# Output-projection schedule in the attention loop, and the shared-bank hand-over between groups

A Trainium2 kernel in raw Bass, reviewed for correctness before it was run.

## The reference

~~~python
import numpy as np
import jax
import jax.numpy as jnp
def _softmax(x, axis=-1):
    return jax.nn.softmax(x, axis=axis)
def _gelu(x):
    return jax.nn.gelu(x, approximate=True)
def _silu(x):
    return jax.nn.silu(x)
def _sigmoid(x):
    return jax.nn.sigmoid(x)
def _layernorm(x, axis=-1, eps=1e-05):
    m = jnp.mean(x, axis=axis, keepdims=True)
    v = jnp.var(x, axis=axis, keepdims=True)
    return (x - m) / jnp.sqrt(v + eps)
def _scatter_add(tgt, idx, src, axis=0):
    return tgt.at[idx].add(src)
def _segment_sum(src, seg, n):
    return jax.ops.segment_sum(src, seg, n)
kernel_name = 'mk_prb_d1_jaxref_r8_89fa24'
def setup_inputs(seed: int=0):
    np.random.seed(seed)
    _w = jnp.asarray
    def _L0_attn_setup():
        import jax, jax.numpy as jnp
        import numpy as np
        H = 32
        G = 8
        D = 128
        HID = 512
        THETA = 10000.0
        def _rope(x, pos):
            half = D // 2
            inv_freq = 1.0 / THETA ** (jnp.arange(0, half, dtype=jnp.float32) / half)
            ang = pos[:, None].astype(jnp.float32) * inv_freq[None, :]
            cos = jnp.cos(ang)[None, None]
            sin = jnp.sin(ang)[None, None]
            x1, x2 = (x[..., :half], x[..., half:])
            return jnp.concatenate([x1 * cos - x2 * sin, x1 * sin + x2 * cos], axis=-1)
        key = jax.random.key(seed)
        ks = jax.random.split(key, 9)
        s = 0.02
        return {'hidden_states': jax.random.normal(ks[0], (1, 256, HID), jnp.float32), 'Wq': jax.random.normal(ks[1], (HID, H * D), jnp.float32) * s, 'bq': jnp.zeros((H * D,), jnp.float32), 'Wk': jax.random.normal(ks[2], (HID, G * D), jnp.float32) * s, 'bk': jnp.zeros((G * D,), jnp.float32), 'Wv': jax.random.normal(ks[3], (HID, G * D), jnp.float32) * s, 'bv': jnp.zeros((G * D,), jnp.float32), 'Wo': jax.random.normal(ks[4], (H * D, HID), jnp.float32) * s, 'bo': jnp.zeros((HID,), jnp.float32)}
    _L0_attn_in = _L0_attn_setup()
    def _L0_ffn_setup():
        import jax, jax.numpy as jnp
        import numpy as np
        MAX_THRESHOLD = 1.0 / 8.0
        SCALING = 32.0 / 16.0
        key = jax.random.key(seed)
        ks = jax.random.split(key, 8)
        B_, S, D, O, E, R = (4, 256, 512, 512, 8, 16)
        sd = 1.0 / np.sqrt(D)
        return {'x': jax.random.normal(ks[0], (B_, S, D), jnp.float32), 'W_base': jax.random.normal(ks[1], (O, D), jnp.float32) * sd, 'b_base': jax.random.normal(ks[2], (O,), jnp.float32) * 0.01, 'W_gate': jax.random.normal(ks[3], (E, D), jnp.float32) * sd, 'W_thr': jax.random.normal(ks[4], (1, D), jnp.float32) * sd, 'b_thr': jax.random.normal(ks[5], (1,), jnp.float32) * 0.01, 'A': jax.random.normal(ks[6], (E, R, D), jnp.float32) * sd, 'B': jax.random.normal(ks[7], (O,), jnp.float32)[None, :, None] * jnp.zeros((E, O, R), jnp.float32) + jax.random.normal(jax.random.fold_in(key, 7), (E, O, R), jnp.float32) * (1.0 / np.sqrt(R))}
    _L0_ffn_in = _L0_ffn_setup()
    _d = {'L0_attn_hidden_states': _L0_attn_in['hidden_states'], 'L0_attn_Wq': _L0_attn_in['Wq'], 'L0_attn_bq': _L0_attn_in['bq'], 'L0_attn_Wk': _L0_attn_in['Wk'], 'L0_attn_bk': _L0_attn_in['bk'], 'L0_attn_Wv': _L0_attn_in['Wv'], 'L0_attn_bv': _L0_attn_in['bv'], 'L0_attn_Wo': _L0_attn_in['Wo'], 'L0_attn_bo': _L0_attn_in['bo'], 'L0_ffn_W_base': _L0_ffn_in['W_base'], 'L0_ffn_b_base': _L0_ffn_in['b_base'], 'L0_ffn_W_gate': _L0_ffn_in['W_gate'], 'L0_ffn_W_thr': _L0_ffn_in['W_thr'], 'L0_ffn_b_thr': _L0_ffn_in['b_thr'], 'L0_ffn_A': _L0_ffn_in['A'], 'L0_ffn_B': _L0_ffn_in['B']}
    _x0 = _d['L0_attn_hidden_states']
    _d['L0_attn_hidden_states'] = jax.random.normal(jax.random.fold_in(jax.random.key(seed), 1), (2, 1024, 512), dtype=_x0.dtype)
    del _x0
    return _d
def reference(L0_attn_hidden_states, L0_attn_Wq, L0_attn_bq, L0_attn_Wk, L0_attn_bk, L0_attn_Wv, L0_attn_bv, L0_attn_Wo, L0_attn_bo, L0_ffn_W_base, L0_ffn_b_base, L0_ffn_W_gate, L0_ffn_W_thr, L0_ffn_b_thr, L0_ffn_A, L0_ffn_B):
    def _L0_attn_ref(hidden_states, Wq, bq, Wk, bk, Wv, bv, Wo, bo):
        import jax, jax.numpy as jnp
        import numpy as np
        H = 32
        G = 8
        D = 128
        HID = 512
        THETA = 10000.0
        def _rope(x, pos):
            half = D // 2
            inv_freq = 1.0 / THETA ** (jnp.arange(0, half, dtype=jnp.float32) / half)
            ang = pos[:, None].astype(jnp.float32) * inv_freq[None, :]
            cos = jnp.cos(ang)[None, None]
            sin = jnp.sin(ang)[None, None]
            x1, x2 = (x[..., :half], x[..., half:])
            return jnp.concatenate([x1 * cos - x2 * sin, x1 * sin + x2 * cos], axis=-1)
        B, S, _ = hidden_states.shape
        R = H // G
        q = hidden_states @ Wq + bq
        k = hidden_states @ Wk + bk
        v = hidden_states @ Wv + bv
        q = q.reshape(B, S, H, D).transpose(0, 2, 1, 3)
        k = k.reshape(B, S, G, D).transpose(0, 2, 1, 3)
        v = v.reshape(B, S, G, D).transpose(0, 2, 1, 3)
        pos = jnp.arange(S)
        q = _rope(q, pos)
        k = _rope(k, pos)
        qg = q.reshape(B, G, R, S, D)
        scores = jnp.einsum('bgrsd,bgtd->bgrst', qg, k) / jnp.sqrt(jnp.float32(D))
        causal = jnp.tril(jnp.ones((S, S), dtype=bool))
        scores = jnp.where(causal[None, None, None], scores, jnp.finfo(scores.dtype).min)
        probs = jax.nn.softmax(scores, axis=-1)
        ctx = jnp.einsum('bgrst,bgtd->bgrsd', probs, v)
        ctx = ctx.reshape(B, H, S, D).transpose(0, 2, 1, 3).reshape(B, S, H * D)
        return ctx @ Wo + bo
    def _L0_ffn_ref(x, W_base, b_base, W_gate, W_thr, b_thr, A, B):
        import jax, jax.numpy as jnp
        import numpy as np
        MAX_THRESHOLD = 1.0 / 8.0
        SCALING = 32.0 / 16.0
        base = jnp.einsum('bsd,od->bso', x, W_base) + b_base
        D = x.shape[-1]
        xf = x.reshape(-1, D)
        gate_logits = jax.nn.softmax(xf @ W_gate.T, axis=-1)
        thresholds = jax.nn.sigmoid(xf @ W_thr.T + b_thr) * MAX_THRESHOLD
        adapted = gate_logits - thresholds
        selected = (adapted >= 0).astype(x.dtype)
        weights = adapted * selected
        wsum = jnp.sum(weights, axis=-1, keepdims=True)
        wsum = jnp.where(wsum == 0, jnp.ones_like(wsum), wsum)
        weights = weights / wsum
        h = jnp.einsum('nd,erd->ner', xf, A)
        moe = jnp.einsum('ner,ne,eor->no', h, weights, B) * SCALING
        out = base + moe.reshape(base.shape)
        return out
    x = L0_attn_hidden_states
    xn = _layernorm(x, axis=-1)
    x = x + _L0_attn_ref(xn, L0_attn_Wq, L0_attn_bq, L0_attn_Wk, L0_attn_bk, L0_attn_Wv, L0_attn_bv, L0_attn_Wo, L0_attn_bo) + _L0_ffn_ref(xn, L0_ffn_W_base, L0_ffn_b_base, L0_ffn_W_gate, L0_ffn_W_thr, L0_ffn_b_thr, L0_ffn_A, L0_ffn_B)
    return x
_drawn_inputs = setup_inputs
def setup_inputs(seed=0):
    import zlib
    import numpy as np
    out = dict(_drawn_inputs(seed))
    spreads = {'L0_attn_bq': (0.0, 0.8),
     'L0_attn_bk': (0.0, 0.8),
     'L0_attn_bv': (0.0, 0.1),
     'L0_attn_bo': (0.0, 0.1)}
    factors = {'L0_attn_Wq': 8.0, 'L0_attn_Wk': 8.0, 'L0_ffn_b_base': 8.0}
    for name, (base, spread) in spreads.items():
        noise = np.random.default_rng([zlib.crc32(name.encode()), seed]).standard_normal(out[name].shape)
        drawn = base * np.exp(spread * noise) if base else spread * noise
        out[name] = jnp.asarray(drawn.astype(out[name].dtype))
    for name, factor in factors.items():
        out[name] = (out[name] * factor).astype(out[name].dtype)
    return out
~~~

## The kernel before

This version passed the check below.

Parts that the change does not touch are left out, as marked.

~~~python
import concourse.bass as bass
from concourse import mybir
from contextlib import ExitStack
B, S, HID = 2, 1024, 512
H, GROUPS, D = 32, 8, 128
RH = H // GROUPS
E, R = 8, 16
P = 128
KT = HID // P
ST = S // P
CH = 512
TC = CH // P
SLOTS = TC + ST
LAG = 2
PART_LAG = 2
PROJ_SLOTS = ((1, 3), (1, 3), (1, 3), (0, 1, 3, 5))
OUT_SLOTS = ((0, 5, 7, 8, 9, 10), (9, 10), (0, 5, 7, 8, 9, 10), (7, 9))
NGATE = E * R + E + 2
NB = RH + 2
EPS = 1e-5
MAX_THR = 1.0 / 8.0
SCALING = 2.0
UNITS = 2 * RH + 2
PRE_UNITS = 4
def chunk_block(s):
    return (0, s) if s < TC else (1, s - TC)
def block_start(s):
    c, j = chunk_block(s)
    return max(j - TC * c, 0) * P
def score_tile(s):
    if s < 3:
        return False, TC + 1 + s
    if 7 <= s < 11:
        return True, s - 7
    if s == 11:
        return True, TC
    return None
def units_of(r, s, has_prev, has_next):
    found = []
    if r == 0 and s == 4:
        found.append(("vturn", 1))
    if (r < RH - 1 or has_next) and s in PROJ_SLOTS[r]:
        found.append(("proj", PRE_UNITS + 2 * r + PROJ_SLOTS[r].index(s)))
    if r == 1 and has_next and s in (5, 7):
        found.append(("vproj", 2 + s // 7))
    if r == RH - 1 and has_next and s == 10:
        found.append(("vturn", 2))
    if r >= 2 or has_prev:
        slots = OUT_SLOTS[r]
        if s in slots:
            found.append(("out", 0 if r >= 2 else -1,
                          (len(OUT_SLOTS[r - 1]) if r % 2 else 0) + slots.index(s)))
    return found
def proj_target(j):
    ahead, j = divmod(j, UNITS)
    if j < PRE_UNITS:
        return ("k", "q")[j % 2], j // 2, ahead * RH
    return "q", j % 2, (j - PRE_UNITS) // 2 + 1 + ahead * RH
def build(nc, x, wq, wk, wv, wo, bqkv, bo, wbase, bbase, wgate, bthr, badapt, tables, rinv_row, out):
    f32, f32r, bf16 = mybir.dt.float32, mybir.dt.float32r, mybir.dt.bfloat16
    ALU = mybir.AluOpType
    ACT = mybir.ActivationFunctionType
    AX = mybir.AxisListType
    ctx = ExitStack()
    with ctx:
        def sb(name, shape, dt=f32):
            return ctx.enter_context(nc.sbuf_tensor(name, shape, dt))
        def sem(name):
            return ctx.enter_context(nc.semaphore(name))
        HI, LO = 0, 1
        xnT = sb("xnT", [P, 2, KT, S], f32r)
        kT = sb("kT", [P, 2, S], f32r)
        qT = sb("qT", [P, 2, S], f32r)
        v = sb("v", [P, 2, ST, D], f32r)
        ctxT = sb("ctxT", [P, 2, RH, S], f32r)
        acc = sb("acc", [P, ST, HID])
        prob = sb("prob", [P, TC * CH + TC * S])
        probT = sb("probT", [P, LAG, 2, CH], f32r)
        wo_parts = sb("wo_parts", [P, 2, 2, 2, HID], f32r)
        wq_parts = sb("wq_parts", [P, 2, KT, D], f32r)
        wk_parts = sb("wk_parts", [P, 2, KT, D], f32r)
        wv_parts = sb("wv_parts", [P, 2, KT, D], f32r)
        wq_raw = sb("wq_raw", [P, KT, D])
        wk_raw = sb("wk_raw", [P, KT, D])
        wv_raw = sb("wv_raw", [P, KT, D])
        wo_raw = sb("wo_raw", [P, 2, HID])
        biased = sb("biased", [P, 2, CH])
        rotated = sb("rotated", [P, 2, CH])
        crossed = sb("crossed", [P, 2, CH])
        vT = sb("vT", [P, S])
        rinv_wide = sb("rinv_wide", [P, 2, CH])
        normed = sb("normed", [P, CH])
        cos_sin = sb("cos_sin", [P, 2, S])
        ident = sb("ident", [P, P])
        ident_b = sb("ident_b", [P, P], bf16)
        mask = sb("mask", [P, P])
        mask_b = sb("mask_b", [P, P], bf16)
        bias = sb("bias", [P, GROUPS * NB + 3])
        bias_now = sb("bias_now", [P, NB])
        neg_max = sb("neg_max", [P, ST])
        row_sum = sb("row_sum", [P, ST])
        rinv = sb("rinv", [P, ST])
        stats = sb("stats", [P, ST, 6])
        moments = sb("moments", [P, 6, ST])
        rstd = sb("rstd", [P, 4, ST])
        gate = sb("gate", [P, 6, E])
        thr = sb("thr", [P, 10])
        zero = sb("zero", [P, 1])
        neg_bthr = sb("neg_bthr", [P, 1])
        bthr_wide = sb("bthr_wide", [P, 1])
        def prob_tile(i):
            if i < TC:
                return prob[:, i * CH:(i + 1) * CH]
            at = TC * CH + (i - TC) * S
            return prob[:, at:at + S]
        ffn = ctxT[:, :, :, :].rearrange("p a r s -> p (a r s)")
        wb_parts = ffn[:, 0:2 * KT * HID].rearrange("p (a k n) -> p a k n", a=2, k=KT)
        at = 2 * KT * HID
        wg_parts = ffn[:, at:at + 2 * KT * NGATE].rearrange("p (a k n) -> p a k n", a=2, k=KT)
        at += 2 * KT * NGATE
        ba_parts = ffn[:, at:at + 2 * HID].rearrange("p (a n) -> p a n", a=2)
        gated_parts = v[:, :, 0, :]
        wb_raw = prob[:, 0:KT * HID].rearrange("p (k n) -> p k n", k=KT)
        at = KT * HID
        wg_raw = prob[:, at:at + KT * NGATE].rearrange("p (k n) -> p k n", k=KT)
        at += KT * NGATE
        ba_raw = prob[:, at:at + HID]
        at += HID
        bias_sum = prob[:, at:at + HID]
        bias_o = prob[:, at + HID:at + 2 * HID]
        at += 2 * HID
        xn = prob[:, at:at + 2 * HID].rearrange("p (a n) -> p a n", a=2)
        gated = vT[:, 0:2 * P].rearrange("p (a n) -> p a n", a=2)
        scores = ctx.enter_context(nc.psum_tensor("scores", [P, 4, CH], f32))
        turned = ctx.enter_context(nc.psum_tensor("turned", [P, LAG, CH], f32))
        attended = ctx.enter_context(nc.psum_tensor("attended", [P, CH], f32))
        shared = ctx.enter_context(nc.psum_tensor("shared", [P, CH], f32))
        def score_bank(i):
            if i < TC:
                return scores[:, i, :]
            b = 2 * (i % 2)
            return scores[:, b:b + 2, :].rearrange("p b n -> p (b n)")
        const_in = sem("const_in")
        const_ok = sem("const_ok")
        zero_ok = sem("zero_ok")
        x_in = [sem(f"x_in{i}") for i in range(2)]
        ffn_in = sem("ffn_in")
        ffn_split = sem("ffn_split")
        bias_ok = sem("bias_ok")
        bias_added = sem("bias_added")
        var_ready = sem("var_ready")
        rstd_ready = sem("rstd_ready")
        stat_step = sem("stat_step")
        sqrt_done = sem("sqrt_done")
        xn_ready = sem("xn_ready")
        x_turned = sem("x_turned")
        x_hi = sem("x_hi")
        x_lo = sem("x_lo")
        base_done = sem("base_done")
        gate_done = sem("gate_done")
        gate_max = sem("gate_max")
        gate_exp = sem("gate_exp")
        gate_step = sem("gate_step")
        weight_step = sem("weight_step")
        gated_ready = sem("gated_ready")
        gated_turned = sem("gated_turned")
        gated_hi = sem("gated_hi")
        gated_lo = sem("gated_lo")
        moe_done = sem("moe_done")
        ffn_added = sem("ffn_added")
        wq_in, wk_in, wv_in, wo_in = sem("wq_in"), sem("wk_in"), sem("wv_in"), sem("wo_in")
        wq_split, wk_split, wv_split, wo_split = (sem("wq_split"), sem("wk_split"),
                                                  sem("wv_split"), sem("wo_split"))
        scored = sem("scored")
        max_ready = sem("max_ready")
        exp_done = sem("exp_done")
        block_turned = sem("block_turned")
        block_hi = sem("block_hi")
        block_lo = sem("block_lo")
        block_used = sem("block_used")
        rinv_ready = sem("rinv_ready")
        rinv_out = sem("rinv_out")
        rinv_in = sem("rinv_in")
        ctx_normed = sem("ctx_normed")
        ctx_hi = sem("ctx_hi")
        ctx_lo = sem("ctx_lo")
        proj_done = sem("proj_done")
        proj_biased = sem("proj_biased")
        bias_moved = sem("bias_moved")
        proj_cos = sem("proj_cos")
        proj_sin = sem("proj_sin")
        proj_rotated = sem("proj_rotated")
        proj_hi = sem("proj_hi")
        proj_lo = sem("proj_lo")
        v_done = sem("v_done")
        v_biased = sem("v_biased")
        v_turned = sem("v_turned")
        v_hi = sem("v_hi")
        v_lo = sem("v_lo")
        out_done = sem("out_done")
        out_added = sem("out_added")
        stored = sem("stored")
# ... lines 203 to 217 left out
        def wait_shared_bank(eng, G, unit):
# ... lines 219 to 221 left out
            elif kind == "vproj":
                eng.wait_ge(v_biased, v_no(G, unit[1]) + 1)
            elif kind == "vturn":
                eng.wait_ge(v_lo, v_no(G, unit[1]) + 1)
            else:
                eng.wait_ge(out_added, out_no(G, unit[1], unit[2]) + 1)
        def wait_batch_stored(eng, b):
# ... lines 229 to 305 left out
        def _(pool):
# ... lines 307 to 314 left out
            def split_q(G, r):
                pool.wait_ge(wq_in, (head_no(G, r) + 1) * 16)
                ahead, r4 = divmod(r, RH)
                if r:
                    pool.wait_ge(proj_done, unit_no(G, UNITS * ahead + (2 + 2 * r4 if r4 else 0)))
                split(wq_parts[:, HI, :, :], wq_parts[:, LO, :, :], wq_raw[:, :, :],
                      wq_split, head_no(G, r) * 2)
# ... lines 322 to 348 left out
            def rotated_low(G, j):
                what, c, _ = proj_target(j)
                to = (qT if what == "q" else kT)[:, :, c * CH:(c + 1) * CH]
                pool.wait_ge(proj_hi, unit_no(G, j) + 1)
                pool.tensor_tensor(to[:, LO, :], rotated[:, j % 2, :], to[:, HI, :].bitcast(f32),
# ... lines 354 to 405 left out
        def _(act):
            def copy(to, source):
                return act.activation(to, source, ACT.Copy)
            def exponentials(G, r, i, first):
# ... lines 410 to 412 left out
                if not first:
                    act.wait_ge(block_turned, slot_no(G, r - 1, i if c == 0 else TC + i) + 1)
                    if i % TC == 0:
                        act.wait_ge(rinv_ready, chunk_no(G, r - 1, c) + 1)
# ... lines 417 to 425 left out
            def projected(G, j):
                what, _, r = proj_target(j)
                if j < PRE_UNITS:
                    column = bias[:, GROUPS * NB + (what == "k"):GROUPS * NB + 1 + (what == "k")]
                else:
                    column = bias_now[:, r - 1:r] if what == "q" else bias_now[:, RH:RH + 1]
                    act.wait_ge(bias_moved, G + 1)
                act.wait_ge(proj_done, unit_no(G, j) + 1)
# ... lines 434 to 438 left out
            def rotated_high(G, j):
                what, c, r = proj_target(j)
                to = (qT if what == "q" else kT)[:, HI, c * CH:(c + 1) * CH]
                act.wait_ge(proj_rotated, unit_no(G, j) + 1)
                if j >= PRE_UNITS:
                    i = TC - 1 if what == "q" and c == 0 else ST - 1
                    act.wait_ge(scored, tile_no(G, r - 1, i) + 1)
                copy(to, rotated[:, j % 2, :]).then_inc(proj_hi, 1)
            def v_projected(G, k):
                c = k % 2
                act.wait_ge(v_done, v_no(G, k) + 1)
                if k >= 2:
                    act.wait_ge(v_turned, v_no(G, k - 2) + 1)
                column = bias_now[:, RH + 1:RH + 2] if k >= 2 else bias[:, GROUPS * NB + 2:]
                act.activation(vT[:, c * CH:(c + 1) * CH], shared[:, :], ACT.Identity,
                               bias=column).then_inc(v_biased, 1)
# ... lines 455 to 468 left out
            def group(G, g, has_prev, has_next):
                for r in range(RH):
                    first = not r and not has_prev
                    for s in range(SLOTS):
# ... lines 473 to 484 left out
                        for u in units_of(r, s, has_prev, has_next):
                            if u[0] == "proj":
                                projected(G, u[1])
                            if u[0] == "vproj":
                                v_projected(G, u[1])
                            if u[0] == "vturn":
                                v_high(G, u[1], has_prev)
                        for u in units_of(r, s - PART_LAG, has_prev, has_next):
# ... lines 493 to 496 left out
            with act.Fori(0, B) as b:
# ... lines 498 to 503 left out
                for k in range(ST + 2):
                    T = b * ST + k
# ... lines 506 to 545 left out
        def _(dve):
# ... lines 547 to 585 left out
            def normalise(G, r, c, first=False):
                n = chunk_no(G, r, c)
                dve.wait_ge(block_used, slot_no(G, r, TC - 1 if c == 0 else SLOTS - 1) + 1)
                dve.wait_ge(rinv_in, (n + 1) * 16)
                if not first:
# ... lines 591 to 605 left out
            def group(G, has_prev, has_next):
                for r in range(RH):
                    first = not r and not has_prev
                    for s in range(SLOTS):
# ... lines 610 to 626 left out
                        for u in units_of(r, s, has_prev, has_next):
                            if u[0] == "vturn":
                                v_low(G, u[1])
                            if u[0] == "out":
                                if has_prev:
                                    add_out(G, u[1], u[2])
                                else:
                                    add_out_first(G, u[2])
            dve.wait_ge(const_in, 16 * 5)
# ... lines 636 to 639 left out
            with dve.Fori(0, B) as b:
# ... lines 641 to 676 left out
                            stat_step, b * 14 + (7 * h + 7))
                    chained(dve.tensor_tensor(rstd[:, 2, four], rstd[:, 2, four],
                                              rstd[:, 3, four], ALU.mult),
                            rstd_ready, b * 2 + (h + 1))
                def normalised(t):
                    T = b * ST + t
                    if t >= 2:
                        dve.wait_ge(x_turned, T - 1)
                    dve.tensor_scalar(xn[:, t % 2, :], acc[:, t, :], moments[:, 3, t:t + 1],
                                      rstd[:, 2, t:t + 1], ALU.subtract, ALU.mult)\
                       .then_inc(xn_ready, 1)
                def gating(t):
                    T = b * ST + t
                    bank = scores[:, 2 + t % 2, :]
                    def step(instruction, k):
                        chained(instruction, gate_step, T * 7 + k)
                    dve.wait_ge(gate_done, T + 1)
                    dve.reduce_max(thr[:, 0:1], bank[:, E * R:E * R + E], AX.X, negate=True)\
                       .then_inc(gate_max, 1)
                    dve.wait_ge(gate_exp, T * 2 + 2)
                    dve.reciprocal(thr[:, 3:4], thr[:, 1:2])
                    step(dve.tensor_scalar(thr[:, 4:5], thr[:, 2:3], 1.0, None, ALU.add), 1)
                    step(dve.reciprocal(thr[:, 5:6], thr[:, 4:5]), 2)
                    step(dve.tensor_scalar(thr[:, 6:7], thr[:, 5:6], MAX_THR, None, ALU.mult), 3)
                    step(dve.tensor_scalar(gate[:, 1, :], gate[:, 0, :], thr[:, 3:4], thr[:, 6:7],
                                           ALU.mult, ALU.subtract), 4)
                    step(dve.tensor_scalar(gate[:, 2, :], gate[:, 1, :], 0.0, None, ALU.max), 5)
                    step(dve.reduce_sum(thr[:, 7:8], gate[:, 2, :], AX.X), 6)
                    step(dve.scalar_tensor_tensor(thr[:, 8:9], thr[:, 7:8], 0.0, thr[:, 7:8],
                                                  ALU.is_equal, ALU.add), 7)
                    chained(dve.reciprocal(thr[:, 9:10], thr[:, 8:9]), weight_step, T * 2 + 1)
                    chained(dve.tensor_scalar(gate[:, 3, :], gate[:, 2, :], thr[:, 9:10], SCALING,
                                              ALU.mult, ALU.mult), weight_step, T * 2 + 2)
                    if t >= 2:
                        dve.wait_ge(gated_turned, T - 1)
                    dve.tensor_tensor(gated[:, t % 2, :].rearrange("p (e r) -> p e r", e=E),
                                      bank[:, 0:E * R].rearrange("p (e r) -> p e r", e=E),
                                      gate[:, 3, :].unsqueeze(2).to_broadcast([P, E, R]),
                                      ALU.mult).then_inc(gated_ready, 1)
                dve.wait_ge(bias_ok, b + 1)
                normalised(0)
                for k in range(ST + 2):
                    T = b * ST + k
                    if k + 1 < ST:
                        normalised(k + 1)
                    if k < ST:
                        dve.wait_ge(x_hi, T + 1)
                        part = xnT[:, :, :, k * P:(k + 1) * P]
                        dve.tensor_tensor(part[:, LO, :, :],
                                          turned[:, k % 2, :].rearrange("p (k s) -> p k s", k=KT),
                                          part[:, HI, :, :].bitcast(f32), ALU.subtract)\
                           .then_inc(x_lo, 1)
                    if k >= 2:
                        dve.wait_ge(gated_hi, T - 1)
                        dve.tensor_tensor(gated_parts[:, LO, :], shared[:, 0:P],
                                          gated_parts[:, HI, :].bitcast(f32), ALU.subtract)\
                           .then_inc(gated_lo, 1)
                    if 1 <= k <= ST:
                        gating(k - 1)
                    if k >= 2:
                        t = k - 2
                        dve.wait_ge(xn_ready, T - 1)
                        dve.tensor_tensor(acc[:, t, :], acc[:, t, :], bias_sum, ALU.add)\
                           .then_inc(bias_added, 1)
                        dve.wait_ge(moe_done, T - 1)
                        dve.wait_ge(bias_added, T - 1)
                        dve.tensor_tensor(acc[:, t, :], acc[:, t, :], scores[:, t % 2, :], ALU.add)\
                           .then_inc(ffn_added, 1)
                G0 = b * GROUPS
                for j in range(PRE_UNITS):
                    cross(G0, j)
                    rotate(G0, j)
                v_low(G0, 0)
                for i in range(TC + 1):
                    row_max(G0, 0, i)
                dve.wait_ge(ffn_added, b * ST + ST)
                group(G0, False, True)
                with dve.Fori(1, GROUPS - 1) as g:
                    group(b * GROUPS + g, True, True)
                last = G0 + (GROUPS - 1)
                group(last, True, False)
                normalise(last, RH - 1, 1)
                for t in range(ST):
                    add_out(last, 1, t)
                wait_batch_stored(dve, b)
        @block.tensor
        def _(pe):
            def product(to, lhs, rhs, first=True, last=True):
                for n, (a, c) in enumerate(((HI, HI), (HI, LO), (LO, HI))):
                    mm = pe.matmul(to, lhs[a], rhs[c], start=first and n == 0,
                                   stop=last and n == 2)
                return mm
            def parts(t, *at):
                return t[(slice(None), HI, *at)], t[(slice(None), LO, *at)]
            def score(G, r, i, first):
                c = i // TC
                if i % TC == 0:
                    ahead, r4 = divmod(r, RH)
                    j = UNITS * ahead + (1 + 2 * c if r4 == 0 else 2 + 2 * r4 + c)
                    pe.wait_ge(proj_lo, unit_no(G, j) + 1)
                if c == 0 and not first:
                    pe.wait_ge(exp_done, tile_no(G, r - 1, 6 + i // 2) + 1)
                if c == 1:
                    pe.wait_ge(exp_done, tile_no(G, r, (1, 3, 4, 5)[i - TC]) + 1)
                bank = score_bank(i)
                q = parts(qT, slice(i * P, (i + 1) * P))
                n = (i + 1) * P
                for at in range(0, n, CH):
                    to = min(at + CH, n)
                    diagonal = to == n
                    mm = product(bank[:, at:to], q, parts(kT, slice(at, to)), last=not diagonal)
                    if diagonal:
                        mm = pe.matmul(bank[:, n - P:n], ident_b[:, :], mask_b[:, :],
                                       start=False, stop=True)
                mm.then_inc(scored, 1)
            def turn_block(G, r, s, first):
                c, j = chunk_block(s)
                if s in (0, TC):
                    pe.wait_ge(exp_done, tile_no(G, r, TC * c + TC - 1) + 1)
                if not first or s >= LAG:
                    pe.wait_ge(block_lo, slot_no(G, r, s - LAG) + 1)
                for i in range(block_start(s) // P, TC):
                    mm = pe.matmul(turned[:, s % 2, i * P:(i + 1) * P],
                                   prob_tile(TC * c + i)[:, j * P:(j + 1) * P], ident[:, :],
                                   is_transpose=True)
                mm.then_inc(block_turned, 1)
            def attend(G, r, s, first):
                c, j = chunk_block(s)
                if j == 0 and not (first and c == 0):
                    pe.wait_ge(ctx_normed, chunk_no(G, r, c))
                if r == 0 and s in (0, TC + TC):
                    pe.wait_ge(v_lo, v_no(G, s // (2 * TC)) + 1)
                pe.wait_ge(block_lo, slot_no(G, r, s) + 1)
                at = block_start(s)
                product(attended[:, at:CH], parts(v, j),
                        (probT[:, s % 2, HI, at:CH], probT[:, s % 2, LO, at:CH]),
                        first=j == 0, last=j == TC * c + TC - 1).then_inc(block_used, 1)
            def project(G, j):
                what, c, r = proj_target(j)
                if what == "q":
                    pe.wait_ge(wq_split, head_no(G, r) * 2 + 2)
                    w = wq_parts
                else:
                    pe.wait_ge(wk_split, (G + r // RH) * 2 + 2)
                    w = wk_parts
                for k in range(KT):
                    mm = product(shared[:, :], parts(w, k),
                                 parts(xnT, k, slice(c * CH, (c + 1) * CH)),
                                 first=k == 0, last=k == KT - 1)
                mm.then_inc(proj_done, 1)
            def project_v(G, k):
                c = k % 2
                pe.wait_ge(wv_split, (G + k // 2) * 2 + 2)
                for b in range(KT):
                    mm = product(shared[:, :], parts(wv_parts, b),
                                 parts(xnT, b, slice(c * CH, (c + 1) * CH)),
                                 first=b == 0, last=b == KT - 1)
                mm.then_inc(v_done, 1)
            def turn_v(G, k):
                u = k % 2
                pe.wait_ge(v_biased, v_no(G, k) + 1)
                for i in range(TC):
                    mm = pe.matmul(shared[:, i * P:(i + 1) * P],
                                   vT[:, (TC * u + i) * P:(TC * u + i + 1) * P], ident[:, :],
                                   is_transpose=True)
                mm.then_inc(v_turned, 1)
            def project_out(G, p, t):
                pe.wait_ge(ctx_lo, chunk_no(G, 2 * p + 1, t // TC) + 1)
                pe.wait_ge(wo_split, G * 4 + (2 * p + 2))
                for h in range(2):
                    r = (2 * p + h) % RH
                    mm = product(shared[:, :], parts(ctxT, r, slice(t * P, (t + 1) * P)),
                                 (wo_parts[:, p % 2, HI, h, :], wo_parts[:, p % 2, LO, h, :]),
                                 first=h == 0, last=h == 1)
                mm.then_inc(out_done, 1)
            def unit(G, u):
                if u[0] == "proj":
                    project(G, u[1])
                elif u[0] == "vproj":
                    project_v(G, u[1])
                elif u[0] == "vturn":
                    turn_v(G, u[1])
                else:
                    project_out(G, u[1], u[2])
            def group(G, has_prev, has_next):
                previous = ("vturn", 0)
                for r in range(RH):
                    first = not r and not has_prev
                    for s in range(SLOTS):
                        turn_block(G, r, s, first)
                        if s == 2:
                            score(G, r, TC + 3, False)
                        if s >= LAG:
                            attend(G, r, s - LAG, first)
                        elif not first:
                            attend(G, r - 1, s - LAG + SLOTS, False)
                        if score_tile(s) is not None and s != 2:
                            ahead, i = score_tile(s)
                            if not ahead or r < RH - 1 or has_next:
                                score(G, r + ahead, i, False)
                        for u in units_of(r, s, has_prev, has_next):
                            wait_shared_bank(pe, G, previous)
                            unit(G, u)
                            previous = u
                return previous
            pe.wait_ge(const_ok, 3)
            with pe.Fori(0, B) as b:
                for k in range(ST + 2):
                    T = b * ST + k
                    if k < ST:
                        pe.wait_ge(xn_ready, T + 1)
                        if k >= 2:
                            pe.wait_ge(x_lo, T - 1)
                        for i in range(KT):
                            mm = pe.matmul(turned[:, k % 2, i * P:(i + 1) * P],
                                           xn[:, k % 2, i * P:(i + 1) * P], ident[:, :],
                                           is_transpose=True)
                        mm.then_inc(x_turned, 1)
                    if k >= 2:
                        pe.wait_ge(gated_ready, T - 1)
                        if k > 2:
                            pe.wait_ge(gated_lo, T - 2)
                        pe.matmul(shared[:, 0:P], gated[:, k % 2, :], ident[:, :],
                                  is_transpose=True).then_inc(gated_turned, 1)
                    if 1 <= k <= ST:
                        t = k - 1
                        if t == 0:
                            pe.wait_ge(ffn_split, b * 6 + 6)
                        pe.wait_ge(x_lo, T)
                        tile = slice(t * P, (t + 1) * P)
                        if t >= 2:
                            pe.wait_ge(gated_ready, T - 2)
                        for i in range(KT):
                            mm = product(scores[:, 2 + t % 2, 0:NGATE], parts(xnT, i, tile),
                                         (wg_parts[:, HI, i, :], wg_parts[:, LO, i, :]),
                                         first=i == 0, last=i == KT - 1)
                        mm.then_inc(gate_done, 1)
                        if t >= 2:
                            pe.wait_ge(ffn_added, T - 2)
                        for i in range(KT):
                            product(scores[:, t % 2, :], parts(xnT, i, tile),
                                    (wb_parts[:, HI, i, :], wb_parts[:, LO, i, :]),
                                    first=i == 0, last=False)
                    if k >= 2:
                        pe.wait_ge(gated_lo, T - 1)
                        product(scores[:, k % 2, :],
                                (gated_parts[:, HI, :], gated_parts[:, LO, :]),
                                (ba_parts[:, HI, :], ba_parts[:, LO, :]),
                                first=False).then_inc(moe_done, 1)
                G0 = b * GROUPS
                for j in range(PRE_UNITS):
                    if j:
                        wait_shared_bank(pe, G0, ("proj", j - 1))
                    project(G0, j)
                wait_shared_bank(pe, G0, ("proj", PRE_UNITS - 1))
                project_v(G0, 0)
                wait_shared_bank(pe, G0, ("vproj", 0))
                project_v(G0, 1)
                wait_shared_bank(pe, G0, ("vproj", 1))
                turn_v(G0, 0)
                pe.wait_ge(ffn_added, b * ST + ST)
                for i in range(TC + 1):
                    score(G0, 0, i, True)
                group(G0, False, True)
                with pe.Fori(1, GROUPS - 1) as g:
                    group(b * GROUPS + g, True, True)
                last = G0 + (GROUPS - 1)
                previous = group(last, True, False)
                for s in (SLOTS - 2, SLOTS - 1):
                    attend(last, RH - 1, s, False)
                for t in range(ST):
                    wait_shared_bank(pe, last, previous)
                    previous = ("out", 1, t)
                    project_out(last, 1, t)
                wait_batch_stored(pe, b)
def position_tables():
    import numpy as np
    half = D // 2
    inv_freq = (1.0 / np.power(np.float32(10000.0),
                               np.arange(half, dtype=np.float32) / np.float32(half))).astype(np.float32)
    angle = (np.arange(S, dtype=np.float32)[None, :] * inv_freq[:, None]).astype(np.float32)
    scale = float(D) ** -0.25
    cos = np.cos(angle.astype(np.float64)) * scale
    sin = np.sin(angle.astype(np.float64)) * scale
    tables = np.zeros((P, 2 * S + 2 * P), np.float32)
    tables[:half, 0:S] = tables[half:, 0:S] = cos
    tables[:half, S:2 * S] = sin
    tables[half:, S:2 * S] = -sin
    tables[:, 2 * S:2 * S + P] = np.eye(P)
    tables[:, 2 * S + P:] = np.where(np.tril(np.ones((P, P), bool)), 0.0, -1e30)
    return tables
def kernel(**inputs):
    import numpy as np
    import concourse.bacc as bacc
    from concourse.bass_utils import run_bass_kernel_spmd
    a = {n: np.asarray(v) for n, v in inputs.items()}
    def by_rows(w, n):
        return w.reshape(KT, P, n, D).transpose(2, 1, 0, 3)
    gate_cols = np.concatenate([a["L0_ffn_A"].reshape(E * R, HID), a["L0_ffn_W_gate"],
                                a["L0_ffn_W_thr"], np.zeros((1, HID), np.float32)]).T
    bq, bk, bv = (a[f"L0_attn_b{n}"].reshape(-1, D) for n in "qkv")
    bias_rows = []
    for g in range(GROUPS):
        n = (g + 1) % GROUPS
        bias_rows += [bq[g * RH + 1], bq[g * RH + 2], bq[g * RH + 3], bq[n * RH], bk[n], bv[n]]
    bias_rows += [bq[0], bk[0], bv[0]]
    arrays = {
        "in_x": a["L0_attn_hidden_states"],
        "in_wq": by_rows(a["L0_attn_Wq"], H),
        "in_wk": by_rows(a["L0_attn_Wk"], GROUPS),
        "in_wv": by_rows(a["L0_attn_Wv"], GROUPS),
        "in_wo": a["L0_attn_Wo"].reshape(H, D, HID),
        "in_bqkv": np.stack(bias_rows).T,
        "in_bo": a["L0_attn_bo"],
        "in_wbase": a["L0_ffn_W_base"].T.reshape(KT, P, HID).transpose(1, 0, 2),
        "in_bbase": a["L0_ffn_b_base"],
        "in_wgate": gate_cols.reshape(KT, P, NGATE).transpose(1, 0, 2),
        "in_bthr": a["L0_ffn_b_thr"],
        "in_badapt": a["L0_ffn_B"].transpose(0, 2, 1).reshape(E * R, HID),
        "in_tables": position_tables(),
    }
    arrays = {n: np.ascontiguousarray(v) for n, v in arrays.items()}
    nc = bacc.Bacc("TRN2", target_bir_lowering=False, num_devices=1)
    f32 = mybir.dt.float32
    args = [nc.dram_tensor(n, v.shape, f32, kind="ExternalInput").ap() for n, v in arrays.items()]
    args.append(nc.dram_tensor("rinv_row", (2, P, TC), f32, kind="Internal").ap())
    args.append(nc.dram_tensor("out", (B, S, HID), f32, kind="ExternalOutput").ap())
    build(nc, *args)
    return run_bass_kernel_spmd(nc, [arrays], core_ids=[0]).results[0]["out"]
~~~

## The change

The change moves the output-projection matmuls to later slots of each head's twelve-slot schedule. They then sit away from slots 5 and 7, and the last one of every head falls in slot 11. The final unit of a group is therefore an output projection instead of the turn of the next V half. The tensor engine's record of the last user of the `shared` bank is set to that output projection when a group follows another one.

~~~diff
--- before.py
+++ after.py
@@ -13,9 +13,9 @@
 SLOTS = TC + ST
 LAG = 2
 PART_LAG = 2
 PROJ_SLOTS = ((1, 3), (1, 3), (1, 3), (0, 1, 3, 5))
-OUT_SLOTS = ((0, 5, 7, 8, 9, 10), (9, 10), (0, 5, 7, 8, 9, 10), (7, 9))
+OUT_SLOTS = ((0, 6, 8, 9, 10, 11), (9, 11), (0, 6, 8, 9, 10, 11), (8, 11))
 NGATE = E * R + E + 2
 NB = RH + 2
 EPS = 1e-5
 MAX_THR = 1.0 / 8.0
@@ -858,9 +858,9 @@
                     turn_v(G, u[1])
                 else:
                     project_out(G, u[1], u[2])
             def group(G, has_prev, has_next):
-                previous = ("vturn", 0)
+                previous = ("out", -2, ST - 1) if has_prev else ("vturn", 0)
                 for r in range(RH):
                     first = not r and not has_prev
                     for s in range(SLOTS):
                         turn_block(G, r, s, first)
~~~

## The check

The check is the build for the chip, then a run in the instruction-level simulator with its race detector on. The run must end, and the outputs must be finite and agree with the reference within bounds. The ways it can end:

A. it passes
B. a data race: two accesses to the same memory (SBUF, PSUM or DRAM) that nothing orders, a PSUM bank conflict among them
C. a semaphore race: a wait that different increments can meet, or an increment or clear that is not ordered with a wait and can change what the wait sees
D. deadlock or hang: instructions wait on each other for ever, whether the build finds the cycle, the simulator stops, or the run times out
E. NaN or inf turns up in an output or on the way
F. wrong values: finite, but they differ from the reference by more than the check allows
G. a read of memory that was never written or still holds another tile's data, or an access out of bounds
H. the build refuses the kernel: no space, an operand or instruction that the hardware rules do not allow, or a check of the builder such as low-precision accumulation
I. the chip stops the program with an error

## The review, before the run

**Unit counts.** `SLOTS` is 4 + 8 = 12, so slot 11 exists. The rows of `OUT_SLOTS` still have 6, 2, 6 and 2 entries. `(len(OUT_SLOTS[r - 1]) if r % 2 else 0) + slots.index(s)` still gives tiles 0 to 5 on even heads and 6, 7 on odd heads. `out_done` and `out_added` still rise by eight per pair, in the same order.

**Two units in one slot.**
- r=0 has proj 1, 3, vturn 4, out 0, 6, 8–11.
- r=1 has proj 1, 3, vproj 5, 7, out 9, 11.
- r=2 has proj 1, 3, out 0, 6, 8–11.
- r=3 has proj 0, 1, 3, 5, out 8, vturn 10, out 11.

No slot carries two units. PE, ACT and DVE all derive their order from `units_of`.

**The `shared` bank within a group.** PE calls `wait_shared_bank(pe, G, previous)` before each unit. At r=3 the V turn in slot 10 waits `out_added` for tile 6. The out unit in slot 11 waits `v_lo` for that turn. Each hand-over is a semaphore on the last reader. This matters because the Trainium skill's PSUM page says engines meeting in one bank and quadrant collide even at different addresses.

**The `shared` bank across groups.** The old ending was vturn 2 at slot 10, which equals `("vturn", 0)` of the next group. The new ending is `("out", 0, 7)` at slot 11. Its existing siblings use p = -1 for the previous group's second pair. With numbering linear in p, (2G+p)·8+t, `("out", -2, ST - 1)` in G is 16G-9, equal to `("out", 0, 7)` in G-1.

Every group with `has_prev` follows one that ran r=3 with `has_next` true, group 0 included, since `r >= 2` admits the out unit. The first group of a batch keeps `("vturn", 0)`, matching `turn_v(G0, 0)`. The last group returns `("out", 0, 7)` to its tail. PE no longer waits on `v_lo` at the group's start. The out unit at slot 11 already did, and `attend` waits on it again.

**Reuse of `ctxT` and `wo_parts`.** Every out unit moves later or stays, so the inputs `ctx_lo` and `wo_split` only get easier. Pair 0 ends at (r=3, slot 11), where it was slot 9. Pair 1 ends at (r=1, slot 11) of the next group, where it was slot 10. Head 0's first half is rewritten only after `block_used` of slot 3, which PE raises in slot 5 of the next group. Head 2's first half comes after slot 5 of r=2. Both follow the last reads. The Pool split of `wo_parts` is not shown, and nothing moved past the head boundary where the buffer would be needed again.

**Deadlock at slot 11.** PE runs `score(G, r + 1, 4)` and then the out unit. That score needs the exponential of tile 1, whose row maximum comes from the score of slot 8. The preamble runs `row_max` for tiles 0 to 4 before a head starts, so DVE should finish tile 4 within slot 11. The shown units loop closes the slot body, so `add_out` follows it. The needed `proj_lo` comes from projections of slot 5 at the latest. No cycle appears.

**Deadlock at slot 6: least trust.** PE's `attend` of slot 4 runs in slot 6 and waits for `ctx_normed` of the first chunk, before the new out unit. DVE's `add_out` in slot 6 waits for that unit. The order is safe if `normalise(G, r, 0)` runs in DVE slot 5 or 6, and would lock if it ran at the head of slot 7. From PE, `normalise` waits only for `block_used` of slot 3, from PE slot 5. The mirrored case at slot 2, with the score hoisted before `attend`, suggests slot 2 and slot 6. The hidden lines precede the units loop, so a slot 6 call comes first.

**Accumulation and numerics.** Each `acc` tile still receives its pairs in the same order. Shapes, dtypes, start flags and memory space do not change.

Chances: A 0.85, B 0.03, C 0.01, D 0.08, E 0.003, F 0.015, G 0.005, H 0.005, I 0.002.

Forecast: A

## The result

The version passed the check.

## An earlier try

An earlier version of this change failed with a data race:

~~~text
PsumBankConflict: PSUM bank conflict (core 0): DVE READ(shared) and the earlier PE WRITE(shared) both use PSUM bank 7, partitions 0-31, and nothing orders them: the earlier instruction is PE instruction #1033 and engine DVE is only synchronized with PE instructions through #1013. Two engines may not access one 2048-byte PSUM bank within the same 32-partition quadrant at the same time, reads included and whether or not their bytes overlap (here partitions 0-127 on PE and 0-127 on DVE): the bank is one single-ported RAM per partition and the hardware does not arbitrate. On trn2 the NEFF runs to completion and NRT reports TRAINIUM_NC_ERROR_TYPE_PSUM_COLLISION (NRT_EXEC_COMPLETED_WITH_ERR, code 1004), a colliding read can return corrupted data and a colliding Activation or DVE write is mostly dropped; measured for every pairing of a PE write, an Activation read or write and a DVE read or write in one block, clean across quadrants and across banks. Order the two with a semaphore wait, or put them on different banks. (neuron-cc's scheduler fences such pairs, in a pass concourse does not run; Tile serializes the accesses to each PSUM bank.)
[cut]
~~~

From that version to this one:

~~~diff
--- before.py
+++ after.py
@@ -853,19 +853,19 @@
                 if u[0] == "proj":
                     project(G, u[1])
                 elif u[0] == "vproj":
                     project_v(G, u[1])
                 elif u[0] == "vturn":
                     turn_v(G, u[1])
                 else:
                     project_out(G, u[1], u[2])
             def group(G, has_prev, has_next):
-                previous = ("vturn", 0)
+                previous = ("out", -2, ST - 1) if has_prev else ("vturn", 0)
                 for r in range(RH):
                     first = not r and not has_prev
                     for s in range(SLOTS):
                         turn_block(G, r, s, first)
                         if s == 2:
                             score(G, r, TC + 3, False)
                         if s >= LAG:
                             attend(G, r, s - LAG, first)
                         elif not first:
~~~

## Which parts matter

Each of these was run through the same check:

- the change without its part at lines 17 to 17 (from `OUT_SLOTS = ((0, 5, 7, 8, 9, 10), (9, 10), (0, 5, 7, 8, 9, 10), (7, 9)`) of the kernel before: failed with a data race ("PsumBankConflict: PSUM bank conflict (core 0): PE WRITE(shared) and the earlier DVE READ(shared) both use PSUM bank 7, partitions 0-31, and nothing orders them: the earlier instruction is DVE instruction #322 and engine PE is only synchronized with DVE instructions through #321. Two engines may not access one 2048-byte PSUM bank within the same 32-partition quadrant at the same time, reads included and whether or not their bytes overlap (here partitions 0-127 on DVE and 0-127 on PE): the bank is one single-ported RAM per partition and the hardware does n")
- the change without its part at lines 862 to 862 (from `previous = ("vturn", 0)`) of the kernel before: failed with a data race ("PsumBankConflict: PSUM bank conflict (core 0): DVE READ(shared) and the earlier PE WRITE(shared) both use PSUM bank 7, partitions 0-31, and nothing orders them: the earlier instruction is PE instruction #1033 and engine DVE is only synchronized with PE instructions through #1013. Two engines may not access one 2048-byte PSUM bank within the same 32-partition quadrant at the same time, reads included and whether or not their bytes overlap (here partitions 0-127 on PE and 0-127 on DVE): the bank is one single-ported RAM per partition and the hardware does ")

## Why

**The hand-over between groups is the place that decides.** All projections, V turns and output projections pass through the one bank `shared`. Before each unit PE calls `wait_shared_bank(pe, G, previous)`, and `previous` names the unit whose result must be read out first. Inside a group the loop sets it with `previous = u`. Only the first unit of a group depends on the start value.

With the new `OUT_SLOTS`, head 3 ends with the V turn in slot 10 and `("out", 0, 7)` in slot 11. The next group's first unit is `("out", -1, 0)`, in slot 0 of head 0. The correct name for the last user, seen from the next group, is therefore `("out", -2, ST - 1)`. The wait becomes `eng.wait_ge(out_added, out_no(G, unit[1], unit[2]) + 1)`, which is met when DVE has added that tile.

**The earlier try decides this.** It had the new slots and the old `previous = ("vturn", 0)`. PE waited for `v_lo`, which the slot 11 unit had already waited for. Nothing held PE for DVE's read of the last tile.

The numbers in the report can be counted out in matmuls from one:
- The first batch's prologue issues 256 in the `ST + 2` loop, 48 for four projections, 24 for two V projections, 4 for the V turn and 23 for five scores, which is 355.
- Group 0 issues 144 block turns, 138 in `attend`, 176 in `score` and 200 in units, which is 658.
- The sum is 1013, the last matmul of `("out", 0, 7)` in group 0.
- Slot 0 of group 1 adds 4 for the block turn, 3 for `attend` and 7 for score tile 5. Six more for the output projection end at 1033.

So DVE, synchronised through #1013, reads the last tile of group 0. PE's #1033, the next output projection, writes the same bank. The new line puts the `out_added` wait between them.

**The two parts need each other.** With the new start value and the old slots, the last unit is the V turn in slot 10. PE then waits for an output tile that was added earlier, and skips `v_lo`. That run failed with PE writing `shared` against an earlier DVE read. The likely reader is the low half of V, but the report does not name it. In the passing version the slot 11 unit waits for `v_lo`, because its `previous` is the slot 10 turn.

**The first group of a batch.** It follows `turn_v(G0, 0)`, so the `if has_prev else` arm keeps `("vturn", 0)`. Using the output name there as well was not run. For the first batch the number would be 16·0 − 9 if numbering is linear, which names no tile.

**The tail.** `group` returns `previous`, which is `("out", 0, 7)` of the last group, and the tail's first `project_out` waits on it.

**Order across engines.** The slot tables are shared through `units_of`, and no slot holds two units. The suspected locks at slots 6 and 11 did not occur. The passing run went through all groups of both batches.

**Not settled.** The bodies of `out_no` and `add_out`, the end of `normalise` and its calls inside DVE's slot loop are left out. That `out_no` is linear in p is inferred from the use of p = -1 and from the pass. Whether the new slots make the kernel faster is not shown.

## On a chip

The pass shows that the simulator's race detector found no unordered pair; it gives no timing on silicon, and no chip run is shown. By the Trainium skill's PSUM page, a collision on the chip lets the run end with status 1004 and can corrupt the data read, so a missed ordering on `shared` could appear there as an error status or wrong numbers.

## The review in hindsight

The forecast was right. The deciding step was naming the last user on both sides of the group boundary: the old ending was the V turn in slot 10, the new one is `("out", 0, 7)` in slot 11, and `("out", -2, ST - 1)` in G gives the same 16G-9 as `("out", 0, 7)` in G-1. It also checked the first group, the tail and the dropped `v_lo` wait. The two runs with only one of the two parts agree with each half of that step.

The pass does not test the ranking of the failures. The review gave its least trust to a lock at slot 6 and put 0.08 on D against 0.03 on B. Both failing runs are data races on `shared`, in versions with one part of the change missing. The doubt about `normalise` rested on lines that are left out, so it was fair to raise it. The hand-over was the place where a small slip costs a bank conflict.

## What to carry to other kernels

When a schedule table is edited, find every start value elsewhere that encodes which entry comes last. In the failing runs the wait on the wrong predecessor was already satisfied, so it neither blocked nor protected anything. Check the boundary between loop trips, the first trip and the tail separately, and ask of each wait whether it names the last reader of the shared bank. Two coupled edits should be judged together, since either one alone failed here.
